# Re-timed post-attention slot tables, and the FFN layer norm on GpSimd staged through the attention output buffer

A Trainium2 kernel in raw Bass, reviewed for correctness before it was run.

## The reference

~~~python
import numpy as np
import jax
import jax.numpy as jnp
def _softmax(x, axis=-1):
    return jax.nn.softmax(x, axis=axis)
def _gelu(x):
    return jax.nn.gelu(x, approximate=True)
def _silu(x):
    return jax.nn.silu(x)
def _sigmoid(x):
    return jax.nn.sigmoid(x)
def _layernorm(x, axis=-1, eps=1e-05):
    m = jnp.mean(x, axis=axis, keepdims=True)
    v = jnp.var(x, axis=axis, keepdims=True)
    return (x - m) / jnp.sqrt(v + eps)
def _scatter_add(tgt, idx, src, axis=0):
    return tgt.at[idx].add(src)
def _segment_sum(src, seg, n):
    return jax.ops.segment_sum(src, seg, n)
kernel_name = 'mk_audio_tower_d1_tok_audfeat256_r4_fd8a9b'
def setup_inputs(seed: int=0):
    np.random.seed(seed)
    _w = jnp.asarray
    def _rec_inputs():
        import jax
        import jax.numpy as jnp
        _rk = jax.random.key(seed)
        x = 7.22013e-05 + 1.00017 * jax.random.normal(jax.random.fold_in(_rk, 1), (4, 750, 64), jnp.float32)
        return x
    x = _rec_inputs()
    def _L0_tok_setup():
        import jax, jax.numpy as jnp
        import numpy as np
        WIN = 9
        key = jax.random.key(seed)
        ks = jax.random.split(key, 4)
        N, L, C, U = (8, 1024, 64, 64)
        x = jax.random.normal(ks[0], (N, L, C), dtype=jnp.float32)
        W_qry = jax.random.normal(ks[1], (C, U), dtype=jnp.float32) * 0.05
        W_key = jax.random.normal(ks[2], (C, U), dtype=jnp.float32) * 0.05
        v = jax.random.normal(ks[3], (U,), dtype=jnp.float32) * 0.05
        b = jnp.zeros((U,), dtype=jnp.float32)
        return {'x': x, 'W_qry': W_qry, 'W_key': W_key, 'v': v, 'b': b}
    _L0_tok_all = _L0_tok_setup()
    _L0_tok_in = {k: v for k, v in _L0_tok_all.items() if k in ('W_qry', 'W_key', 'v', 'b')}
    del _L0_tok_all
    def _L0_attn_setup():
        import jax, jax.numpy as jnp
        import numpy as np
        SEQ_LEN = 512
        EMBED_DIM = 64
        BATCH = 8
        LN_EPS = 1e-05
        def _layernorm(x, g, b):
            mu = jnp.mean(x, axis=-1, keepdims=True)
            var = jnp.mean(jnp.square(x - mu), axis=-1, keepdims=True)
            return (x - mu) * jax.lax.rsqrt(var + LN_EPS) * g + b
        key = jax.random.key(seed)
        ks = jax.random.split(key, 8)
        C = EMBED_DIM
        x = jax.random.normal(ks[0], (BATCH, SEQ_LEN, C), dtype=jnp.float32)
        qkv_w = jax.random.normal(ks[1], (C, 3 * C), dtype=jnp.float32) * 0.02
        qkv_b = jnp.zeros((3 * C,), dtype=jnp.float32)
        proj_w = jax.random.normal(ks[2], (C, C), dtype=jnp.float32) * 0.02
        proj_b = jnp.zeros((C,), dtype=jnp.float32)
        ln1_g = jnp.ones((C,), dtype=jnp.float32)
        ln1_b = jnp.zeros((C,), dtype=jnp.float32)
        ln2_g = jnp.ones((C,), dtype=jnp.float32)
        ln2_b = jnp.zeros((C,), dtype=jnp.float32)
        bias_table = jax.random.truncated_normal(ks[3], -2.0, 2.0, (2 * SEQ_LEN - 1,), dtype=jnp.float32) * 0.02
        scale = jnp.asarray(1.0 / np.sqrt(C), dtype=jnp.float32)
        return {'x': x, 'ln1_g': ln1_g, 'ln1_b': ln1_b, 'qkv_w': qkv_w, 'qkv_b': qkv_b, 'bias_table': bias_table, 'scale': scale, 'proj_w': proj_w, 'proj_b': proj_b, 'ln2_g': ln2_g, 'ln2_b': ln2_b}
    _L0_attn_all = _L0_attn_setup()
    _L0_attn_in = {k: v for k, v in _L0_attn_all.items() if k in ('ln1_g', 'ln1_b', 'qkv_w', 'qkv_b', 'bias_table', 'scale', 'proj_w', 'proj_b', 'ln2_g', 'ln2_b')}
    del _L0_attn_all
    def _L0_ffn_setup():
        import jax, jax.numpy as jnp
        import numpy as np
        B, T, D, H, E = (16, 1024, 64, 128, 8)
        key = jax.random.key(seed)
        ks = jax.random.split(key, 5)
        x = jax.random.normal(ks[0], (B, T, D), dtype=jnp.float32)
        gate_w = jax.random.normal(ks[1], (D, E), dtype=jnp.float32) * 0.02
        gate_b = jnp.zeros((E,), dtype=jnp.float32)
        W1 = jax.random.normal(ks[2], (E, D, H), dtype=jnp.float32) * 0.02
        b1 = jnp.zeros((E, H), dtype=jnp.float32)
        W2 = jax.random.normal(ks[3], (E, H, D), dtype=jnp.float32) * 0.02
        b2 = jnp.zeros((E, D), dtype=jnp.float32)
        return {'x': x, 'gate_w': gate_w, 'gate_b': gate_b, 'W1': W1, 'b1': b1, 'W2': W2, 'b2': b2}
    _L0_ffn_all = _L0_ffn_setup()
    _L0_ffn_in = {k: v for k, v in _L0_ffn_all.items() if k in ('gate_w', 'gate_b', 'W1', 'b1', 'W2', 'b2')}
    del _L0_ffn_all
    return {'x': x, 'L0_tok_W_qry': _L0_tok_in['W_qry'], 'L0_tok_W_key': _L0_tok_in['W_key'], 'L0_tok_v': _L0_tok_in['v'], 'L0_tok_b': _L0_tok_in['b'], 'L0_attn_ln1_g': _L0_attn_in['ln1_g'], 'L0_attn_ln1_b': _L0_attn_in['ln1_b'], 'L0_attn_qkv_w': _L0_attn_in['qkv_w'], 'L0_attn_qkv_b': _L0_attn_in['qkv_b'], 'L0_attn_bias_table': _L0_attn_in['bias_table'], 'L0_attn_scale': _L0_attn_in['scale'], 'L0_attn_proj_w': _L0_attn_in['proj_w'], 'L0_attn_proj_b': _L0_attn_in['proj_b'], 'L0_attn_ln2_g': _L0_attn_in['ln2_g'], 'L0_attn_ln2_b': _L0_attn_in['ln2_b'], 'L0_ffn_gate_w': _L0_ffn_in['gate_w'], 'L0_ffn_gate_b': _L0_ffn_in['gate_b'], 'L0_ffn_W1': _L0_ffn_in['W1'], 'L0_ffn_b1': _L0_ffn_in['b1'], 'L0_ffn_W2': _L0_ffn_in['W2'], 'L0_ffn_b2': _L0_ffn_in['b2']}
def reference(x, L0_tok_W_qry, L0_tok_W_key, L0_tok_v, L0_tok_b, L0_attn_ln1_g, L0_attn_ln1_b, L0_attn_qkv_w, L0_attn_qkv_b, L0_attn_bias_table, L0_attn_scale, L0_attn_proj_w, L0_attn_proj_b, L0_attn_ln2_g, L0_attn_ln2_b, L0_ffn_gate_w, L0_ffn_gate_b, L0_ffn_W1, L0_ffn_b1, L0_ffn_W2, L0_ffn_b2):
    import jax
    import jax.numpy as jnp
    def _L0_tok_ref(x, W_qry, W_key, v, b):
        import jax, jax.numpy as jnp
        import numpy as np
        WIN = 9
        N, L, C = x.shape
        n_w = L - WIN + 1
        idx = jnp.arange(n_w)[:, None] + jnp.arange(WIN)[None, :]
        x_win = x[:, idx]
        x_ctr = x[:, WIN // 2:WIN // 2 + n_w]
        key = jnp.einsum('nwsc,cu->nwsu', x_win, W_key)
        qry = jnp.einsum('nwc,cu->nwu', x_ctr, W_qry)
        score = jnp.einsum('nwsu,u->nws', jnp.tanh(qry[:, :, None, :] + key + b), v)
        weight = jax.nn.softmax(score, axis=2)
        out = jnp.einsum('nwsc,nws->nwc', x_win, weight)
        return out
    def _L0_attn_ref(x, ln1_g, ln1_b, qkv_w, qkv_b, bias_table, scale, proj_w, proj_b, ln2_g, ln2_b):
        import jax, jax.numpy as jnp
        import numpy as np
        SEQ_LEN = 512
        EMBED_DIM = 64
        BATCH = 8
        LN_EPS = 1e-05
        def _layernorm(x, g, b):
            mu = jnp.mean(x, axis=-1, keepdims=True)
            var = jnp.mean(jnp.square(x - mu), axis=-1, keepdims=True)
            return (x - mu) * jax.lax.rsqrt(var + LN_EPS) * g + b
        B, N, C = x.shape
        h = _layernorm(x, ln1_g, ln1_b)
        qkv = h @ qkv_w + qkv_b
        q, k, v = jnp.split(qkv, 3, axis=-1)
        coords = jnp.arange(N)
        rel_idx = coords[None, :] - coords[:, None] + (N - 1)
        rel_bias = bias_table[rel_idx]
        attn = jnp.einsum('bnc,bmc->bnm', q, k) + rel_bias
        attn = jax.nn.softmax(attn, axis=-1) * scale
        out = jnp.einsum('bnm,bmc->bnc', attn, v)
        out = out @ proj_w + proj_b
        out = _layernorm(out, ln2_g, ln2_b)
        return out
    def _L0_ffn_ref(x, gate_w, gate_b, W1, b1, W2, b2):
        import jax, jax.numpy as jnp
        import numpy as np
        B, T, D, H, E = (16, 1024, 64, 128, 8)
        Bb, Tt, Dd = x.shape
        Ee = gate_w.shape[1]
        xf = x.reshape(-1, Dd)
        N = xf.shape[0]
        logits = xf @ gate_w + gate_b
        probs = jax.nn.softmax(logits, axis=-1)
        top2_vals, top2_idx = jax.lax.top_k(probs, 2)
        cw = jnp.zeros((N, Ee), dtype=xf.dtype).at[jnp.arange(N)[:, None], top2_idx].add(top2_vals)
        def step(acc, params):
            w1, bb1, w2, bb2, we = params
            h = jax.nn.gelu(xf @ w1 + bb1, approximate=False)
            y = h @ w2 + bb2
            return (acc + we[:, None] * y, None)
        out, _ = jax.lax.scan(step, jnp.zeros_like(xf), (W1, b1, W2, b2, cw.T))
        return out.reshape(Bb, Tt, Dd)
    h = _L0_tok_ref(x, L0_tok_W_qry, L0_tok_W_key, L0_tok_v, L0_tok_b)
    h = h + _L0_attn_ref(_layernorm(h, axis=-1), L0_attn_ln1_g, L0_attn_ln1_b, L0_attn_qkv_w, L0_attn_qkv_b, L0_attn_bias_table, L0_attn_scale, L0_attn_proj_w, L0_attn_proj_b, L0_attn_ln2_g, L0_attn_ln2_b)
    h = h + _L0_ffn_ref(_layernorm(h, axis=-1), L0_ffn_gate_w, L0_ffn_gate_b, L0_ffn_W1, L0_ffn_b1, L0_ffn_W2, L0_ffn_b2)
    return h
_drawn_inputs = setup_inputs
def setup_inputs(seed=0):
    import zlib
    import numpy as np
    out = dict(_drawn_inputs(seed))
    spreads = {'L0_tok_b': (0.0, 0.8),
     'L0_attn_ln1_g': (1.0, 0.6),
     'L0_attn_ln1_b': (0.0, 0.8),
     'L0_attn_qkv_b': (0.0, 0.41),
     'L0_attn_proj_b': (0.0, 0.1),
     'L0_attn_ln2_g': (1.0, 0.2),
     'L0_attn_ln2_b': (0.0, 0.1),
     'L0_ffn_gate_b': (0.0, 0.8),
     'L0_ffn_b1': (0.0, 0.8),
     'L0_ffn_b2': (0.0, 0.468)}
    factors = {'L0_tok_W_qry': 7.075,
     'L0_attn_qkv_w': 8.0,
     'L0_attn_bias_table': 8.0,
     'L0_attn_proj_w': 3.091,
     'L0_ffn_gate_w': 4.712,
     'L0_ffn_W1': 8.0,
     'L0_ffn_W2': 8.0}
    for name, (base, spread) in spreads.items():
        noise = np.random.default_rng([zlib.crc32(name.encode()), seed]).standard_normal(out[name].shape)
        drawn = base * np.exp(spread * noise) if base else spread * noise
        out[name] = jnp.asarray(drawn.astype(out[name].dtype))
    for name, factor in factors.items():
        out[name] = (out[name] * factor).astype(out[name].dtype)
    return out
~~~

## The kernel before

This version passed the check below.

Parts that the change does not touch are left out, as marked.

~~~python
from contextlib import ExitStack
import concourse.bass as bass
from concourse import mybir
ALU = mybir.AluOpType
ACT = mybir.ActivationFunctionType
AX = mybir.AxisListType
F32 = mybir.dt.float32
F32R = mybir.dt.float32r
B, L, C = 4, 750, 64
WIN = 9
NW = L - WIN + 1
P = 14 * WIN
NT = -(-NW // P)
NP = NT * P
HALF = NP // 2
TAIL = WIN - 1
GROUPS = NP // WIN + 1
TW = GROUPS * WIN
QKW = 776
H, E = 128, 8
EPS = 1e-5
BIG = 3.0e38
TABLE = 1023
EDGE = 96
NE = P - EDGE
LO = 32
RC = 3
MH = NW // 2
LEAD = 2 * NW - 2 - (TABLE - 1)
ZW = (NT - 1) * P + NW
GROUPS_T = P // WIN + 1
EXT = ZW + P
def at_least(eng, sem, value):
    if isinstance(value, int) and value <= 0:
        return
    eng.wait_ge(sem, value)
def by_slot(*batches):
    slots = {}
    for b, parts in enumerate(batches):
        for part, slot in enumerate(parts):
            slots.setdefault(slot, []).append((b, part))
    return slots
def audio_tower(nc, xrow, xcol, w_qry, w_key, tok_v, tok_b, ln1_g, ln1_b, qkv_w, qkv_b, rtable, scale,
                proj_w, proj_b, ln2_g, ln2_b, gate_w, gate_b, w1, b1, w2, b2, out):
    with ExitStack() as ctx:
        def sb(name, shape, dt=F32):
            return ctx.enter_context(nc.sbuf_tensor(name, shape, dt))
        def sem(name):
            return ctx.enter_context(nc.semaphore(name))
        ps = ctx.enter_context(nc.psum_tensor("ps", [128, 8, 512], F32))
        table_ext = nc.dram_tensor("table_ext", (EXT,), F32)
# ... lines 52 to 112 left out
        st2, st3 = sb("st2", [P, NT, 6]), sb("st3", [P, NT, 6])
        ln2, ln3 = sb("ln2", [P, 8, NT]), sb("ln3", [P, 8, NT])
        h1 = xr[0:P, :, :, :, :].rearrange("p j i h c -> p (j i h c)")\
            .rearrange("p (b i c) -> p b i c", b=B, c=C)
        n3 = [n1[:, n % 2, :, :, :] for n in range(B)]
        pt = sb("pt", [P, 6, NT, E])
        pm = sb("pm", [P, 4, NT])
# ... lines 120 to 127 left out
        RG, RH = 5, 6
# ... lines 129 to 134 left out
        HI_DVE = (2, 5)
# ... lines 136 to 141 left out
        prep_dve, prep_mm, prep_act, prep_pool = sem("prep_dve"), sem("prep_mm"), sem("prep_act"), sem("prep_pool")
        qk_mm, k_ev, q_ev = sem("qk_mm"), sem("k_ev"), sem("q_ev")
        sum_dve, sum_pool, tanh_h, tanh_f, tl_dve, tl_pool, f_mm = (
            sem("sum_dve"), sem("sum_pool"), sem("tanh_h"), sem("tanh_f"), sem("tl_dve"), sem("tl_pool"),
            sem("f_mm"))
        smax_chain, shifted, wexp, aw_done = sem("smax_chain"), sem("shifted"), sem("wexp"), sem("aw_done")
        f_copied, fT_mm, h0_off, s2_pow, s3_pow, s2_done, v9_blank = (
            sem("f_copied"), sem("fT_mm"), sem("h0_off"), sem("s2_pow"), sem("s3_pow"), sem("s2_done"),
            sem("v9_blank"))
        n3T_mm, lg_mm, lg_read, cwT_mm, b2_mm = sem("n3T_mm"), sem("lg_mm"), sem("lg_read"), sem("cwT_mm"), sem("b2_mm")
        n1_even, n1_odd = sem("n1_even"), sem("n1_odd")
        awT_mm, awT_ev, tok_mm, ln1_chain, h0_out, ln1_var, ln1_pow, n1_done = (
            sem("awT_mm"), sem("awT_ev"), sem("tok_mm"), sem("ln1_chain"), sem("h0_out"), sem("ln1_var"),
            sem("ln1_pow"), sem("n1_done"))
        hT_mm, hS_h, hS_l, k_mm, kS_h, kS_l, v_mm, v_h, v_l = (
            sem("hT_mm"), sem("hS_h"), sem("hS_l"), sem("k_mm"), sem("kS_h"), sem("kS_l"), sem("v_mm"),
            sem("v_h"), sem("v_l"))
        q_mm, q_h, q_l, s_mm, s_max, p_done = (sem("q_mm"), sem("q_h"), sem("q_l"), sem("s_mm"),
                                               sem("s_max"), sem("p_done"))
        pT_mm, pT_hi, pT_lo, pv_mm = sem("pT_mm"), sem("pT_hi"), sem("pT_lo"), sem("pv_mm")
        rinv_done, o_read, o_bias, var2, h1_done, var3, n3_done = (
            sem("rinv_done"), sem("o_read"), sem("o_bias"), sem("var2"), sem("h1_done"), sem("var3"),
            sem("n3_done"))
        pool_chain, post_dve, post_mm, nS_h, nS_l, lg_shift, lg_exp, cw_done, cw_h, cw_l, base_done = (
            sem("pool_chain"), sem("post_dve"), sem("post_mm"), sem("nS_h"), sem("nS_l"), sem("lg_shift"),
            sem("lg_exp"), sem("cw_done"), sem("cw_h"), sem("cw_l"), sem("base_done"))
        up_mm, cb_mm, gelu_done, gw_done, gh_act, gh_dve, gl_pool, gl_dve, down_mm = (
            sem("up_mm"), sem("cb_mm"), sem("gelu_done"), sem("gw_done"), sem("gh_act"), sem("gh_dve"),
            sem("gl_pool"), sem("gl_dve"), sem("down_mm"))
        y_copied, yT_mm, y_add, y_sum = sem("y_copied"), sem("yT_mm"), sem("y_add"), sem("y_sum")
        TOKW, ATTW, FFNW = 8 * 16, 12 * 16, 13 * 16
        REST = L - (NT - 1) * P
        KCH = 2 * (WIN // RC)
        KC = 2 * B * E
        block = ctx.enter_context(nc.Block())
        S0 = B * NT
        def x(*slots):
            return tuple(S0 + n for n in slots)
        PE_POST = by_slot((13, 14, 15, 20.5, 21.5, 23), (19, 20, 21) + x(5, 7, 9), x(11, 13, 15, 24, 26, 30),
                          x(28, 32, 34, 43, 45, 47))
        ACT_POST = by_slot((13, 14, 16, 21, 22), (19, 20, 22) + x(6, 8), x(12, 14, 18, 25, 27),
                           x(29, 33, 37, 44, 46, 13, 14, 15, 22, 23, 24))
        DVE_POST = by_slot((7, 8, 8, 8, 8, 10, 11, 11, 11, 11, 14, 15, 16, 16, 16) + (17,) * 4 + (18,) * 4 + (19,) * 4
                           + (20,) * 4 + (22, 23, S0 + 1),
                           (13, 14, 14, 14, 14, 16, 17, 17, 17, 17, 20, 21, 22, 22, 22) + (23,) * 4
                           + x(0) * 3 + x(1) * 3 + x(2) * 3 + x(3) * 3 + x(6, 8, 10),
                           (19, 20, 20, 20, 20, 23) + x(0, 0, 0, 0, 12, 14, 16, 16, 17, 18, 18)
                           + x(19) * 4 + x(20) * 4 + x(21) * 4 + x(22, 22, 25, 27, 31),
                           x(8, 9, 9, 9, 9, 17, 18, 18, 18, 18, 29, 33, 35, 35, 36, 37, 37)
                           + x(38) * 4 + x(39) * 4 + x(40) * 4 + x(41, 41, 44, 46, 48))
        POOL_POST = by_slot((), (), (0, 0, 0, 0) + x(0, 0, 0, 0), x(5, 9, 9, 14, 18))
        assert all(sum(p[0] == b for ps in DVE_POST.values() for p in ps) == 34 for b in range(B))
        def halves(bank, rows=128):
            return ps[0:rows, bank:bank + 2, 0:HALF]
        def cols(t):
            return t.rearrange("p (h n) -> p h n", h=2)
        def n_dve(k):
            return k // E * len(HI_DVE) + sum(e < k % E for e in HI_DVE)
        @block.sync
        def _(sp):
            def col(t):
                return t.rearrange("(c a) -> c a", a=1)
            sp.wait_ge(pad_set, 1)
            sp.dma_start(xT[:, 0, 0:L], xcol[0]).then_inc(x_in[0], 16)
            sp.wait_ge(blank_set, 1)
            for hf in range(2):
                rows = slice(C * hf, C * hf + C)
                sp.dma_start(wk2[rows, rows], w_key).then_inc(tokw_in, 16)
                sp.dma_start(wq2[rows, rows], w_qry).then_inc(tokw_in, 16)
                sp.dma_start(tokb[rows, :], col(tok_b)).then_inc(tokw_in, 16)
                sp.dma_start(v2[rows, hf:hf + 1], col(tok_v)).then_inc(tokw_in, 16)
            sp.dma_start(xT[:, 1, 0:L], xcol[1]).then_inc(x_in[1], 16)
            for hf in range(2):
                rows = slice(C * hf, C * hf + C)
                sp.dma_start(gcol[rows, :], col(ln1_g)).then_inc(attw_in, 16)
                sp.dma_start(bcol[rows, :], col(ln1_b)).then_inc(attw_in, 16)
                for n in range(2):
                    sp.dma_start(qkb[rows, n:n + 1], col(qkv_b[C * n:C * n + C])).then_inc(attw_in, 16)
                sp.dma_start(wqkv[rows, :], qkv_w).then_inc(attw_in, 16)
            sp.dma_start(bvc[:, :], col(qkv_b[2 * C:3 * C])).then_inc(attw_in, 16)
            sp.dma_start(wproj[:, :], proj_w).then_inc(attw_in, 16)
            sp.wait_ge(pad_set, 2)
            for b in range(B):
                j, hf = b // 2, b % 2
                sp.dma_start(xr[0:P, j, 0:NT - 1, hf, :],
                             xrow[b, 0:(NT - 1) * P, :].rearrange("(i p) c -> p i c", p=P)).then_inc(xrow_in, 16)
                sp.dma_start(xr[0:REST, j, NT - 1, hf, :], xrow[b, (NT - 1) * P:L, :]).then_inc(xrow_in, 16)
            sp.dma_start(scalec[:, :], bass.AP(scale.tensor, 0, [[0, 128], [1, 1]])).then_inc(ffnw_in, 16)
            sp.dma_start(bass.AP(table_ext, 0, [[1, LEAD], [1, 1]]),
# ... lines 231 to 238 left out
            for hf in range(2):
                rows = slice(C * hf, C * hf + C)
                sp.dma_start(gatew[rows, :], gate_w).then_inc(ffnw_in, 16)
                sp.dma_start(w1s[rows, :, :], w1.rearrange("e c h -> c e h")).then_inc(ffnw_in, 16)
            sp.dma_start(b1s[:, :], b1).then_inc(ffnw_in, 16)
            sp.dma_start(w2s[:, :, :], w2.rearrange("e h c -> h e c")).then_inc(ffnw_in, 16)
# ... lines 245 to 253 left out
        def add_window(eng, k, r):
# ... lines 255 to 257 left out
            return eng.tensor_tensor(ts[:, k % 2, r, :].rearrange("p (g i) -> p g i", i=WIN), q,
                                     key.to_broadcast([128, GROUPS, WIN]), ALU.add)
        def low_part(eng, k, r):
            return eng.tensor_tensor(tl[:, k % 2, r, 0:TW], ts[:, k % 2, r, :], f32(th[:, k % 2, r, 0:TW]),
                                     ALU.subtract)
        RP = RC - 1
        @block.gpsimd
        def _(pool):
# ... lines 266 to 302 left out
                    low_part(nc.gpsimd, k - 1, RP).then_inc(tl_pool, 1)
            def split(hi, lo, src, after=None):
                nc.gpsimd.tensor_copy(hi, src).then_inc(prep_pool, 1)
                n[0] += 1
                pool.wait_ge(prep_pool, n[0])
                nc.gpsimd.tensor_tensor(lo, src, f32(hi), ALU.subtract)
            n = [1]
            pool.wait_ge(const_set, 1)
            for j in range(2):
                pool.wait_ge(ln1_var, j + 1)
                nc.gpsimd.tensor_tensor(ln[:, 5, :], ln[:, 4, :], half_neg[:, :], ALU.pow).then_inc(ln1_pow, 1)
                pool.wait_ge(ln1_pow, 2 * j + 1)
                nc.gpsimd.tensor_tensor(ln[:, 6, :], ln[:, 0, :], ln[:, 5, :], ALU.mult).then_inc(ln1_pow, 1)
                if j == 0:
                    pool.wait_ge(ffnw_in, FFNW)
                    split(gate_h[:, :], gate_l[:, :], gatew[:, :])
                    split(b2_h[:, :], b2_l[:, :], b2s[:, :])
                    split(w2_hl[:, :, 0, :], w2_hl[:, :, 1, :], w2s[:, :, :])
            for half in (slice(0, E // 2), slice(E // 2, E)):
                split(w1_h[:, half, :], w1_l[:, half, :], w1s[:, half, :])
            nc.gpsimd.memset(f32(cwS[:, :]), 0.0).then_inc(prep_pool, 1)
            pool.wait_ge(n1_even, 2)
            pool.wait_ge(n1_odd, 2)
            for b in range(B):
                nc.gpsimd.tensor_tensor(h0[:, b, :, :], h0[:, b, :, :], b2b[:, :, :].to_broadcast([P, NT, C]),
                                        ALU.add).then_inc(h0_off, 1)
            pool.wait_ge(h0_off, B)
            links = [0]
            def link(ins):
                links[0] += 1
                ins.then_inc(pool_chain, 1)
                pool.wait_ge(pool_chain, links[0])
            def post(b, part):
                def wide(t):
                    return t[:, :, :].to_broadcast([P, NT, C])
                def rows(t):
                    return t.unsqueeze(2).to_broadcast([P, NT, C])
                o = ob[:, b % 2, :, :]
                once, again = n3[b][:, :, 0, :], n3[b][:, :, 1, :]
                if part == 0:
                    pool.wait_ge(o_read, 2 * b + 2)
                    link(nc.gpsimd.tensor_tensor(o, o, ol[:, b % 2, :, :], ALU.add))
                    nc.gpsimd.tensor_tensor(o, o, wide(projb), ALU.add).then_inc(o_bias, 1)
                if part == 1:
                    pool.wait_ge(var2, b + 1)
                    link(nc.gpsimd.tensor_tensor(ln2[:, 5, :], ln2[:, 4, :], half_neg[:, 0:NT], ALU.pow))
                    nc.gpsimd.tensor_tensor(ln2[:, 6, :], ln2[:, 0, :], ln2[:, 5, :], ALU.mult).then_inc(s2_pow, 1)
                if part == 2 and b < B - 1:
                    pool.wait_ge(s2_pow, b + 1)
                    link(nc.gpsimd.tensor_tensor(o, o, rows(ln2[:, 5, :]), ALU.mult))
                    link(nc.gpsimd.tensor_tensor(o, o, rows(ln2[:, 6, :]), ALU.add))
                if part == 3:
                    if b == B - 1:
                        pool.wait_ge(s2_done, 1)
                    link(nc.gpsimd.tensor_tensor(o, o, wide(g2b), ALU.mult))
                    nc.gpsimd.tensor_tensor(h1[:, b, :, :], o, h0[:, b, :, :], ALU.add).then_inc(h1_done, 1)
                if part == 4:
                    pool.wait_ge(var3, b + 1)
                    link(nc.gpsimd.tensor_tensor(ln3[:, 5, :], ln3[:, 4, :], half_neg[:, 0:NT], ALU.pow))
                    nc.gpsimd.tensor_tensor(ln3[:, 6, :], ln3[:, 0, :], ln3[:, 5, :], ALU.mult).then_inc(s3_pow, 1)
                if part == 5:
                    pool.wait_ge(s3_pow, b + 1)
                    at_least(pool, n3T_mm, 2 * (b - 1))
                    link(nc.gpsimd.tensor_tensor(once, h1[:, b, :, :], rows(ln3[:, 5, :]), ALU.mult))
                if part == 6:
                    link(nc.gpsimd.tensor_tensor(once, once, rows(ln3[:, 6, :]), ALU.add))
                if part == 7:
                    nc.gpsimd.tensor_copy(again, once).then_inc(n3_done, 1)
            for b, parts in ((0, (0, 1, 2, 3)), (1, (0,)), (0, (4, 5, 6, 7)), (1, (1, 2, 3)), (2, (0,)),
                             (1, (4, 5, 6, 7)), (2, (1, 2, 3))):
                for part in parts:
                    post(b, part)
            for k in range(KC):
                for b, part in POOL_POST.get(S0 + k, ()):
                    post(b, part)
                if k < KC and k % E not in HI_DVE:
                    pool.wait_ge(gh_act, k + 1 - n_dve(k + 1))
                    at_least(pool, down_mm, k - RH + 1)
                    nc.gpsimd.tensor_tensor(gl[:, k % RH, :], gw[:, k % RG, :], f32(gh[:, k % RH, :]),
                                            ALU.subtract).then_inc(gl_pool, 1)
        @block.vector
        def _(dve):
            nc.vector.memset(xT[:, :, L:NP], 0.0).then_inc(pad_set, 1)
            nc.vector.memset(xr[EDGE:128, :, NT - 1, :, :], 0.0).then_inc(pad_set, 1)
            nc.vector.memset(b2s[:, :], 0.0).then_inc(b2_blank, 1)
            nc.vector.memset(f32(v9[:, :, :, :, :]), 0.0)
            for j in range(2):
                nc.vector.memset(qbuf[:, j, 0:4], 0.0)
                nc.vector.memset(qbuf[:, j, 4 + NP:QKW], 0.0)
                if j == 1:
                    nc.vector.memset(kbuf[:, j, NP:QKW], 0.0)
            nc.vector.memset(awE[:, :, :, 0:EDGE], 0.0)
            nc.vector.memset(kbuf[:, 0, NP:QKW], 0.0).then_inc(edge_set, 1)
            dve.wait_ge(edge_set, 1)
            dve.wait_ge(tokw_in, TOKW)
            nine = [128, WIN, 2]
            v_high, v_low = (bass.AP(v9, 2 * n, [[4 * WIN * WIN, 128], [4 * WIN + 4, WIN], [1, 2]]) for n in range(2))
            nc.vector.tensor_copy(v_high, v2[:, :].unsqueeze(1).to_broadcast(nine)).then_inc(prep_dve, 1)
            dve.wait_ge(prep_dve, 1)
            nc.vector.tensor_tensor(v_low, v2[:, :].unsqueeze(1).to_broadcast(nine), f32(v_high),
                                    ALU.subtract).then_inc(prep_dve, 1)
            def queries(j):
                dve.wait_ge(qk_mm, j + 1)
                nc.vector.tensor_scalar(cols(qbuf[:, j, 4:4 + NP]), halves(6), tokb[:, 0:1], None,
                                        ALU.add).then_inc(q_ev, 1)
            def weights():
                dve.wait_ge(attw_in, ATTW)
                w = wqkv[:, 0:2 * C].rearrange("p (n c) -> p n c", n=2).unsqueeze(2).to_broadcast([128, 2, 2, C])
                nc.vector.tensor_scalar(wqk[:, :, :, :], w, gcol[:, 0:1], None, ALU.mult).then_inc(prep_dve, 1)
                dve.wait_ge(prep_dve, 3)
                flat_w = wqk[:, :, :, :].rearrange("p n d c -> p n (d c)")
# ... lines 414 to 417 left out
            def weights_out():
                dve.wait_ge(prep_mm, 3)
                dve.wait_ge(prep_act, 1)
                nc.vector.tensor_tensor(qkc[:, :], ps[:, 6, 0:2], qkb[:, :], ALU.add).then_inc(prep_dve, 1)
                nc.vector.tensor_tensor(tvc[:, :], ps[0:C, 6, 2:3], bvc[:, :], ALU.add).then_inc(prep_dve, 1)
            def values_folded():
                dve.wait_ge(prep_mm, 4)
                dve.wait_ge(ffnw_in, FFNW)
                nc.vector.tensor_scalar(wvp[:, :], ps[:, 6, 128:128 + C], gcol[:, 0:1], scalec[:, 0:1], ALU.mult,
                                        ALU.mult).then_inc(prep_dve, 1)
                dve.wait_ge(prep_dve, 8)
                nc.vector.tensor_copy(wvp_h[:, :], wvp[:, :]).then_inc(prep_dve, 1)
                dve.wait_ge(prep_dve, 9)
                nc.vector.tensor_tensor(wvp_l[:, :], wvp[:, :], f32(wvp_h[:, :]), ALU.subtract).then_inc(prep_dve, 1)
                nc.vector.scalar_tensor_tensor(out=projb[:, 0, :], in0=ps[0:P, 6, 256:256 + C],
                                               scalar=scalec[0:P, 0:1], in1=projb[:, 0, :], op0=ALU.mult,
                                               op1=ALU.add).then_inc(prep_dve, 1)
            def window_softmax(j):
                f = ps[0:P, 4 + j, 0:NT * WIN * 4].rearrange("p (i r l h) -> p i r l h", r=WIN, l=2, h=2)
                e = es[:, j, :, :].rearrange("p (h i) r -> p h i r", h=2)
                dve.wait_ge(fT_mm, j + 1)
                for h in range(2):
                    ins = nc.vector.tensor_reduce(e[:, h, :, :], f[:, :, :, :, h], AX.X, ALU.add)
                ins.then_inc(smax_chain, 1)
                dve.wait_ge(smax_chain, 4 * j + 1)
                nc.vector.tensor_reduce(mx[:, j, :], es[:, j, :, :], AX.X, ALU.max).then_inc(smax_chain, 1)
                dve.wait_ge(smax_chain, 4 * j + 2)
                nc.vector.tensor_tensor(es[:, j, :, :], es[:, j, :, :],
                                        mx[:, j, :].unsqueeze(2).to_broadcast([P, 2 * NT, WIN]),
                                        ALU.subtract).then_inc(shifted, 1)
            def window_weights(j):
# ... lines 449 to 453 left out
                for h in range(2):
                    ins = nc.vector.tensor_tensor(
                        aw[:, NT * h:NT * h + NT, :].rearrange("p t (g r) -> p t g r", r=WIN),
                        es[:, j, NT * h:NT * h + NT, :].unsqueeze(2).to_broadcast([P, NT, GROUPS_T, WIN]),
                        band[:, :, :].unsqueeze(1).to_broadcast([P, NT, GROUPS_T, WIN]), ALU.mult)
                    ins.then_inc(aw_done, 1)
                nc.vector.tensor_reduce(mx[:, j, :], es[:, j, :, :], AX.X, ALU.add).then_inc(smax_chain, 1)
                dve.wait_ge(smax_chain, 4 * j + 3)
                nc.vector.reciprocal(rs[:, j, :], mx[:, j, :]).then_inc(smax_chain, 1)
# ... lines 463 to 493 left out
            def row_moments(part, chain, src, stats, w, var_scale, eps):
# ... lines 495 to 497 left out
                if part == 1:
                    nc.vector.tensor_tensor(w[:, 7, :], stats[:, :, 1], stats[:, :, 4], ALU.add)
                    nc.vector.tensor_tensor(w[:, 2, :], stats[:, :, 2], stats[:, :, 5], ALU.add)
                    ins = nc.vector.tensor_tensor(w[:, 1, :], stats[:, :, 1], stats[:, :, 4], ALU.subtract)
                if part == 2:
                    nc.vector.tensor_scalar(w[:, 0, :], w[:, 7, :], -0.5, None, ALU.mult)
                    ins = nc.vector.tensor_tensor(w[:, 3, :], w[:, 1, :], w[:, 1, :], ALU.mult)
                if part == 3:
                    ins = nc.vector.scalar_tensor_tensor(out=w[:, 3, :], in0=w[:, 3, :], scalar=C / 4.0,
                                                         in1=w[:, 2, :], op0=ALU.mult, op1=ALU.add)
                if part == 4:
                    return nc.vector.tensor_scalar(w[:, 4, :], w[:, 3, :], var_scale, eps, ALU.mult, ALU.add)
                return chain(ins)
            lc = [0]
# ... lines 512 to 515 left out
            def first_norm(j):
                for hf in range(2):
                    b = 2 * j + hf
                    dve.wait_ge(tok_mm, b + 1)
                    o = ps[0:P, hf, 0:NT * C].rearrange("p (i c) -> p i c", c=C)
                    r = rs[:, j, NT * hf:NT * hf + NT].unsqueeze(2).to_broadcast([P, NT, C])
                    nc.vector.tensor_tensor(h0[:, b, :, :], o, r, ALU.mult).then_inc(h0_out, 1)
                dve.wait_ge(h0_out, 2 * j + 2)
                if j == 1:
                    dve.wait_ge(n1_odd, 1)
                rows = h0[:, 2 * j:2 * j + 2, :, :].rearrange("p b i c -> p (b i) c")
                for part in range(5):
                    ins = row_moments(part, ln1_link, rows, st, ln, (1.0 + EPS) / C, EPS * EPS)
                ins.then_inc(ln1_var, 1)
            def row_split(b):
# ... lines 531 to 534 left out
            def first_splits(b):
                dve.wait_ge(kS_h, b + 1)
                nc.vector.scalar_tensor_tensor(out=cols(kS[C:128, b, :]), in0=ps[C:128, 2:4, 0:HALF],
                                               scalar=qkc[C:128, 1:2], in1=cols(f32(kS[C:128, b, :])),
                                               op0=ALU.add, op1=ALU.subtract).then_inc(kS_l, 1)
                dve.wait_ge(q_h, b + 1)
                nc.vector.scalar_tensor_tensor(out=cols(qL[b]), in0=halves(0), scalar=qkc[:, 0:1],
                                               in1=cols(f32(qH[:, b, :])), op0=ALU.add,
                                               op1=ALU.subtract).then_inc(q_l, 1)
                dve.wait_ge(v_h, b + 1)
                v = ps[0:P, 4 + 2 * (b % 2), 0:NT * C].rearrange("p (i c) -> p i c", c=C)
                nc.vector.tensor_tensor(v_hl[:, b, :, 1, :], v, f32(v_hl[:, b, :, 0, :]), ALU.subtract).then_inc(v_l, 1)
            def normalize(b):
# ... lines 548 to 550 left out
                for i in range(NT):
                    ins = nc.vector.tensor_scalar(n1[:, 0, i, :, :], h0[:, b, i, :].unsqueeze(1).to_broadcast([P, 2, C]),
                                                  ln[:, 5, i:i + 1], ln[:, 6, i:i + 1], ALU.mult, ALU.add)
                ins.then_inc(n1_even, 1)
            window_weights(1)
            first_norm(0)
            normalize(0)
            row_split(0)
            row_split(1)
            first_norm(1)
            first_splits(0)
            normalize(2)
            row_split(2)
            first_splits(1)
            row_split(3)
            first_splits(2)
            first_splits(3)
            dve.wait_ge(hankel_in, 16)
            dve.wait_ge(prep_dve, 11)
            def scores(n):
                i = n % NT
                dve.wait_ge(s_mm, n + 1)
                at_least(dve, p_done, n - 1)
                bias = bass.AP(hankel, P * i + NW - 1, [[ZW, P], [-MH, 2], [-1, MH]])
                s = bass.AP(ps, 2 * (i % 2) * 512, [[8 * 512, P], [513, 2], [1, MH]])
                nc.vector.tensor_tensor_reduce(
                    out=sc[:, i % 2, :].rearrange("p (h m) -> p h m", h=2), in0=s, in1=bias, scale=-1.0, scalar=BIG,
                    op0=ALU.add, op1=ALU.min, accum_out=nmax[:, i % 2:i % 2 + 1]).then_inc(s_max, 1)
            def probs_low(n):
                i = n
                at_least(dve, pv_mm, n - 1)
                for h in range(2):
                    dve.wait_ge(pT_hi, 2 * n + h + 1)
                    c = slice(HALF * h, HALF * h + HALF)
                    nc.vector.tensor_tensor(pT_l[:, i % 2, c], ps[0:P, 4 + h, 0:HALF], f32(pT_h[:, i % 2, c]),
                                            ALU.subtract).then_inc(pT_lo, 1)
            def attention_out(n):
                b, g = n // 2, n % 2
                tiles = slice(3 * g, 3 * g + 3)
                dve.wait_ge(p_done, 3 * n + 3)
                nc.vector.reciprocal(rinv[:, tiles], rsum[:, tiles]).then_inc(rinv_done, 1)
                dve.wait_ge(rinv_done, n + 1)
                dve.wait_ge(pv_mm, 3 * n + 3)
                at_least(dve, h1_done, b - 1)
                o = ps[0:P, 6, 0:3 * 2 * C].rearrange("p (i l c) -> p i l c", l=2, c=C)
                r = rinv[:, tiles].unsqueeze(2).to_broadcast([P, 3, C])
                nc.vector.tensor_tensor(ob[:, b % 2, tiles, :], o[:, :, 0, :], r, ALU.mult)
                nc.vector.tensor_tensor(ol[:, b % 2, tiles, :], o[:, :, 1, :], r, ALU.mult).then_inc(o_read, 1)
            links = [0]
            def post(b, part):
                def link(ins):
                    links[0] += 1
                    return ins.then_inc(post_dve, 1)
                def wide(t):
                    return t.unsqueeze(2).to_broadcast([P, NT, E])
                lg, eq, p, s1, s2 = (pt[:, n, :, :] for n in range(5))
                top, total, inv, first = (pm[:, n, :] for n in range(4))
                rk = rank[:, :].unsqueeze(1).to_broadcast([P, NT, E])
                def pick(step, src, sel):
                    if step == 0:
                        link(nc.vector.tensor_reduce(top, src, AX.X, ALU.max))
                    if step == 1:
                        link(nc.vector.tensor_tensor(eq, src, wide(top), ALU.is_equal))
                    if step == 2:
                        link(nc.vector.tensor_tensor(eq, eq, rk, ALU.mult))
                    if step == 3:
                        link(nc.vector.tensor_reduce(first, eq, AX.X, ALU.max))
                    if step == 4:
                        link(nc.vector.tensor_tensor(sel, eq, wide(first), ALU.is_equal))
                at_least(dve, post_dve, links[0])
                if part < 5:
                    if part == 0:
                        dve.wait_ge(o_bias, b + 1)
                    ins = row_moments(part, link, ob[:, b % 2, :, :], st2, ln2, 1.0 / C, EPS)
                    if part == 4:
                        ins.then_inc(var2, 1)
                elif part < 10:
                    if part == 5:
                        dve.wait_ge(h1_done, b + 1)
                    ins = row_moments(part - 5, link, h1[:, b, :, :], st3, ln3, 1.0 / C, EPS)
                    if part == 9:
                        ins.then_inc(var3, 1)
# ... lines 633 to 638 left out
                elif part == 12:
                    dve.wait_ge(lg_mm, b + 1)
                    nc.vector.tensor_tensor(lg, ps[0:P, 7, 0:NT * E].rearrange("p (i e) -> p i e", e=E),
                                            gateb[:, :, :].to_broadcast([P, NT, E]), ALU.add).then_inc(lg_read, 1)
                elif part == 13:
                    dve.wait_ge(lg_read, b + 1)
                    link(nc.vector.tensor_reduce(top, lg, AX.X, ALU.max))
                elif part == 14:
                    nc.vector.tensor_tensor(lg, lg, wide(top), ALU.subtract).then_inc(lg_shift, 1)
                elif part == 15:
                    dve.wait_ge(lg_exp, b + 1)
                    link(nc.vector.tensor_reduce(total, lg, AX.X, ALU.add))
                elif part == 16:
                    link(nc.vector.reciprocal(inv, total))
                elif part == 17:
                    link(nc.vector.tensor_tensor(p, lg, wide(inv), ALU.mult))
                elif part < 23:
                    pick(part - 18, p, s1)
                elif part == 23:
                    link(nc.vector.scalar_tensor_tensor(out=lg, in0=s1, scalar=-2.0, in1=p, op0=ALU.mult, op1=ALU.add))
                elif part < 29:
                    pick(part - 24, lg, s2)
                elif part == 29:
                    link(nc.vector.tensor_tensor(s1, s1, s2, ALU.add))
                elif part == 30:
                    nc.vector.tensor_tensor(cws[:, :, :], s1, p, ALU.mult).then_inc(cw_done, 1)
                elif part < 33:
                    h = part - 31
# ... lines 667 to 670 left out
                else:
                    dve.wait_ge(b2_mm, b + 1)
                    nc.vector.tensor_tensor(h1[:, b, :, :], ps[0:P, 7, 0:NT * C].rearrange("p (i c) -> p i c", c=C),
                                            h1[:, b, :, :], ALU.add).then_inc(base_done, 1)
            scores(0)
            scores(1)
            for n in range(B * NT):
                if n >= 3 and n % 3 == 0:
                    attention_out(n // 3 - 1)
                for b, part in DVE_POST.get(n, ()):
                    post(b, part)
                probs_low(n)
# ... lines 683 to 685 left out
            def y_down(n):
# ... lines 687 to 689 left out
                y = ps[0:P, 6, 0:3 * 128].rearrange("p (t l c) -> p t l c", l=2, c=C)
                nc.vector.tensor_tensor(yo[:, b, tiles, :], y[:, :, 0, :], h1[:, b, tiles, :], ALU.add).then_inc(y_add, 1)
                dve.wait_ge(y_add, n + 1)
                nc.vector.tensor_tensor(yo[:, b, tiles, :], y[:, :, 1, :], yo[:, b, tiles, :], ALU.add).then_inc(y_sum, 1)
            for k in range(KC + 1):
                for b, part in DVE_POST.get(S0 + k, ()):
                    post(b, part)
                if k < KC:
# ... lines 698 to 700 left out
                    nc.vector.tensor_tensor(gw[:, k % RG, :], ge[:, k % RG, :], ps[:, 2 + k % 2, 0:HALF],
                                            ALU.mult).then_inc(gw_done, 1)
                m = k - 1
                if m >= 0 and m % E in HI_DVE:
# ... lines 705 to 719 left out
        def _(act):
# ... lines 721 to 759 left out
            def normalize(b):
# ... lines 761 to 763 left out
                for i in range(NT):
                    n = NT * hf + i
                    ins = nc.scalar.activation(n1[:, hf, i, :, :], h0[:, b, i, :].unsqueeze(1).to_broadcast([P, 2, C]),
                                               ACT.Identity, bias=ln[:, 6, n:n + 1], scale=ln[:, 5, n:n + 1])
                ins.then_inc(n1_odd, 1)
# ... lines 769 to 811 left out
            def post(b, part):
# ... lines 813 to 819 left out
                if part >= 8:
                    act.wait_ge(s3_pow, b + 1)
                    at_least(act, n3T_mm, 2 * (b - 1))
                    for i in range(2 * (part - 8), 2 * (part - 8) + 2):
                        ins = nc.scalar.activation(n3[b][:, i, :, :], h1[:, b, i, :].unsqueeze(1).to_broadcast([P, 2, C]),
                                                   ACT.Identity, bias=ln3[:, 6, i:i + 1], scale=ln3[:, 5, i:i + 1])
                    if part == 10:
                        ins.then_inc(n3_done, 1)
                if part < 2:
                    h = part
# ... lines 830 to 843 left out
            for n in range(B * NT):
                probs_high(n)
                if n + 1 < B * NT:
                    probs(n + 1)
                for b, part in ACT_POST.get(n, ()):
                    post(b, part)
            HI_LAG = 2
            for k in range(KC + HI_LAG):
                for b, part in ACT_POST.get(S0 + k, ()):
                    post(b, part)
                if k < KC:
# ... lines 855 to 867 left out
        def _(pe):
# ... lines 869 to 894 left out
            def value_weights():
                pe.wait_ge(prep_act, 1)
                pe.wait_ge(prep_dve, 7)
                for half in (slice(0, C), slice(C, 128)):
                    ins = mm(ps[half, 6, 128:128 + C], wvt[:, :], wproj[:, :], start=True, stop=True)
                mm(ps[0:P, 6, 256:256 + C], tvc[:, 0:1].to_broadcast([C, P]), wproj[:, :],
                   start=True, stop=True).then_inc(prep_mm, 1)
            def window_scores(k):
# ... lines 903 to 1046 left out
            def post(b, step):
# ... lines 1048 to 1052 left out
                if step < 2:
                    pe.wait_ge(n3_done, b + 1)
                    for i in range(3):
                        ins = tp(ps[:, 7, P * i:P * i + P],
                                 n3[b][:, 3 * step + i, :, :].rearrange("p d c -> p (d c)"), ident[0:P, 0:P])
                    ins.then_inc(n3T_mm, 1)
                elif step == 2:
# ... lines 1060 to 1079 left out
            for n in range(B * NT):
                probs_up(n)
                if n + 2 < B * NT:
                    scores(n + 2)
                for b, step in PE_POST.get(n - 0.5, ()):
                    post(b, step)
                values(n)
                for b, step in PE_POST.get(n, ()):
                    post(b, step)
            def up(k):
# ... lines 1090 to 1115 left out
            LAG = 5
            for k in range(KC + LAG):
# ... lines 1118 to 1121 left out
                if k < KC:
                    up(k)
                for b, step in PE_POST.get(S0 + k, ()):
                    post(b, step)
                if k >= LAG:
# ... lines 1127 to 1130 left out
_INS = ['x', 'x_columns', 'L0_tok_W_qry', 'L0_tok_W_key', 'L0_tok_v', 'L0_tok_b', 'L0_attn_ln1_g', 'L0_attn_ln1_b',
# ... lines 1132 to 1134 left out
def kernel(**inputs):
# ... lines 1136 to 1140 left out
    for name in _INS:
# ... lines 1142 to 1152 left out
        args.append(nc.dram_tensor(f"in_{name}", a.shape, mybir.dt.from_np(a.dtype), kind="ExternalInput").ap())
    args.append(nc.dram_tensor("out_0", (B, NW, C), F32, kind="ExternalOutput").ap())
# ... lines 1155 to 1158 left out
~~~

## The change

The change shortens the GpSimd part of the layer norm before the FFN. The scaled rows go into the spent half of `ob`, and one broadcast add then writes both copies in `n3[b]`, which removes the separate copy and one chained step. Since `ob` now lives longer, `attention_out` waits on `n3_done` instead of `h1_done` before reusing it. The post-attention steps of batches 0 and 1 move about one slot later on TensorE, ScalarE and VectorE, so that each engine meets its input closer to when it is ready.

~~~diff
--- before.py
+++ after.py
@@ -176,21 +176,21 @@
         block = ctx.enter_context(nc.Block())
         S0 = B * NT
         def x(*slots):
             return tuple(S0 + n for n in slots)
-        PE_POST = by_slot((13, 14, 15, 20.5, 21.5, 23), (19, 20, 21) + x(5, 7, 9), x(11, 13, 15, 24, 26, 30),
+        PE_POST = by_slot((13.5, 14.5, 15.5, 20.5, 21.5, 23), (19.5, 20, 21) + x(5, 7, 9), x(11, 13, 15, 24, 26, 30),
                           x(28, 32, 34, 43, 45, 47))
-        ACT_POST = by_slot((13, 14, 16, 21, 22), (19, 20, 22) + x(6, 8), x(12, 14, 18, 25, 27),
+        ACT_POST = by_slot((14, 15, 17, 21, 22), (20, 21, 22) + x(6, 8), x(12, 14, 18, 25, 27),
                            x(29, 33, 37, 44, 46, 13, 14, 15, 22, 23, 24))
-        DVE_POST = by_slot((7, 8, 8, 8, 8, 10, 11, 11, 11, 11, 14, 15, 16, 16, 16) + (17,) * 4 + (18,) * 4 + (19,) * 4
-                           + (20,) * 4 + (22, 23, S0 + 1),
-                           (13, 14, 14, 14, 14, 16, 17, 17, 17, 17, 20, 21, 22, 22, 22) + (23,) * 4
+        DVE_POST = by_slot((7, 8, 8, 8, 8, 10, 11, 11, 11, 11, 15, 16, 17, 17, 17) + (18,) * 5 + (19,) * 5 + (20,) * 6
+                           + (22, 23, S0 + 1),
+                           (13, 14, 14, 14, 14, 16, 17, 17, 17, 17, 21, 22, 22, 22, 22) + (23,) * 4
                            + x(0) * 3 + x(1) * 3 + x(2) * 3 + x(3) * 3 + x(6, 8, 10),
                            (19, 20, 20, 20, 20, 23) + x(0, 0, 0, 0, 12, 14, 16, 16, 17, 18, 18)
                            + x(19) * 4 + x(20) * 4 + x(21) * 4 + x(22, 22, 25, 27, 31),
                            x(8, 9, 9, 9, 9, 17, 18, 18, 18, 18, 29, 33, 35, 35, 36, 37, 37)
                            + x(38) * 4 + x(39) * 4 + x(40) * 4 + x(41, 41, 44, 46, 48))
-        POOL_POST = by_slot((), (), (0, 0, 0, 0) + x(0, 0, 0, 0), x(5, 9, 9, 14, 18))
+        POOL_POST = by_slot((), (), (0, 0, 0, 0) + x(0, 0, 0), x(5, 9, 9, 14, 18))
         assert all(sum(p[0] == b for ps in DVE_POST.values() for p in ps) == 34 for b in range(B))
         def halves(bank, rows=128):
             return ps[0:rows, bank:bank + 2, 0:HALF]
         def cols(t):
@@ -337,9 +337,8 @@
                     return t[:, :, :].to_broadcast([P, NT, C])
                 def rows(t):
                     return t.unsqueeze(2).to_broadcast([P, NT, C])
                 o = ob[:, b % 2, :, :]
-                once, again = n3[b][:, :, 0, :], n3[b][:, :, 1, :]
                 if part == 0:
                     pool.wait_ge(o_read, 2 * b + 2)
                     link(nc.gpsimd.tensor_tensor(o, o, ol[:, b % 2, :, :], ALU.add))
                     nc.gpsimd.tensor_tensor(o, o, wide(projb), ALU.add).then_inc(o_bias, 1)
@@ -361,16 +360,17 @@
                     link(nc.gpsimd.tensor_tensor(ln3[:, 5, :], ln3[:, 4, :], half_neg[:, 0:NT], ALU.pow))
                     nc.gpsimd.tensor_tensor(ln3[:, 6, :], ln3[:, 0, :], ln3[:, 5, :], ALU.mult).then_inc(s3_pow, 1)
                 if part == 5:
                     pool.wait_ge(s3_pow, b + 1)
+                    link(nc.gpsimd.tensor_tensor(o, h1[:, b, :, :], rows(ln3[:, 5, :]), ALU.mult))
+                if part == 6:
                     at_least(pool, n3T_mm, 2 * (b - 1))
-                    link(nc.gpsimd.tensor_tensor(once, h1[:, b, :, :], rows(ln3[:, 5, :]), ALU.mult))
-                if part == 6:
-                    link(nc.gpsimd.tensor_tensor(once, once, rows(ln3[:, 6, :]), ALU.add))
-                if part == 7:
-                    nc.gpsimd.tensor_copy(again, once).then_inc(n3_done, 1)
-            for b, parts in ((0, (0, 1, 2, 3)), (1, (0,)), (0, (4, 5, 6, 7)), (1, (1, 2, 3)), (2, (0,)),
-                             (1, (4, 5, 6, 7)), (2, (1, 2, 3))):
+                    twice = [P, NT, 2, C]
+                    nc.gpsimd.tensor_tensor(n3[b], o.unsqueeze(2).to_broadcast(twice),
+                                            ln3[:, 6, :].unsqueeze(2).unsqueeze(3).to_broadcast(twice),
+                                            ALU.add).then_inc(n3_done, 1)
+            for b, parts in ((0, (0, 1, 2, 3)), (1, (0,)), (0, (4, 5, 6)), (1, (1, 2, 3)), (2, (0,)),
+                             (1, (4, 5, 6)), (2, (1, 2, 3))):
                 for part in parts:
                     post(b, part)
             for k in range(KC):
                 for b, part in POOL_POST.get(S0 + k, ()):
@@ -590,9 +590,9 @@
                 dve.wait_ge(p_done, 3 * n + 3)
                 nc.vector.reciprocal(rinv[:, tiles], rsum[:, tiles]).then_inc(rinv_done, 1)
                 dve.wait_ge(rinv_done, n + 1)
                 dve.wait_ge(pv_mm, 3 * n + 3)
-                at_least(dve, h1_done, b - 1)
+                at_least(dve, n3_done, b - 1)
                 o = ps[0:P, 6, 0:3 * 2 * C].rearrange("p (i l c) -> p i l c", l=2, c=C)
                 r = rinv[:, tiles].unsqueeze(2).to_broadcast([P, 3, C])
                 nc.vector.tensor_tensor(ob[:, b % 2, tiles, :], o[:, :, 0, :], r, ALU.mult)
                 nc.vector.tensor_tensor(ol[:, b % 2, tiles, :], o[:, :, 1, :], r, ALU.mult).then_inc(o_read, 1)
~~~

## The check

The check is the build for the chip, then a run in the instruction-level simulator with its race detector on. The run must end, and the outputs must be finite and agree with the reference within bounds. The ways it can end:

A. it passes
B. a data race: two accesses to the same memory (SBUF, PSUM or DRAM) that nothing orders, a PSUM bank conflict among them
C. a semaphore race: a wait that different increments can meet, or an increment or clear that is not ordered with a wait and can change what the wait sees
D. deadlock or hang: instructions wait on each other for ever, whether the build finds the cycle, the simulator stops, or the run times out
E. NaN or inf turns up in an output or on the way
F. wrong values: finite, but they differ from the reference by more than the check allows
G. a read of memory that was never written or still holds another tile's data, or an access out of bounds
H. the build refuses the kernel: no space, an operand or instruction that the hardware rules do not allow, or a check of the builder such as low-precision accumulation
I. the chip stops the program with an error

## The review, before the run

**Slot tables, greatest risk.** `by_slot` appends batch 0 before batch 1 within a slot, so equal slots have a fixed program order. The new orders near the end of attention are:

- TensorE: (1,0)@19.5, (1,1)@20, (0,3)@20.5, (1,2)@21, (0,4)@21.5.
- ScalarE: (1,0)@20, then slot 21 holds (0,3) and then (1,1), then (0,4) and (1,2)@22.
- VectorE: (1,10)@21, then slot 22 holds (0,31) and then (1,11) to (1,14), then (0,32)@23.

TensorE step 1 of batch 1 transposes `n3` into `ps[:, 7, P * i:P * i + P]`. ScalarE part 1 and VectorE part 11 read it, signalling `nS_h` and `nS_l`. TensorE step 3 of batch 0 makes the transposed combine weights (`cwT_mm`), which ScalarE part 3 and VectorE part 31 read.

The visible post steps (transposes, logits, b2 product) all use bank 7. The attention phase visibly uses banks 0–3 for scores, 4–5 for pT and 6 for pv. Step 3 therefore almost surely writes bank 7 too. It must then wait until (1,1) has been read: `nS_h >= 4` and `nS_l >= 4`. Those wait lines are omitted. Nothing else visible supplied that order in the earlier passing version: `cw_done` comes from VectorE slot 20, and `p_done` 22 is raised before ScalarE's posts of slot 20.

With that wait the new order closes a cycle:

- ScalarE (0,3) waits for `cwT_mm >= 1`.
- TensorE (0,3) waits for `nS_h >= 4`.
- The fourth `nS_h` comes from ScalarE (1,1), behind (0,3) in the same slot.

VectorE has the same inversion, since (0,31) now precedes (1,11). Before the change, ScalarE had (1,1)@20 and (0,3)@21, and VectorE had (1,11)@21 and (0,31)@22. Both agreed with TensorE.

If step 3 had no such wait, it could overwrite bank 7 before it was read. The Trainium skill's PSUM page also makes a TensorE write beside another engine's read in one bank and quadrant a collision.

**Earlier slots.** Batch 0 is consistent: TensorE 13.5/14.5/15.5, ScalarE 14/15/17, VectorE 15/16/17. TensorE at 14.5 needs VectorE slot 15, whose `attention_out(4)` needs from TensorE only `values(14)`, already issued.

**`ob` reuse.** Part 5 overwrites `o` after part 3 read it. `var3` orders this, because VectorE computes `var3` only after `h1_done`. Part 5 is linked before part 6 reads `o`. `attention_out` for batch 2 needs `n3_done >= 1` at slot 15, and for batch 3 `n3_done >= 2` at slot 21. These waits cover the last reads by batches 0 and 1.

**Can the new waits block?** GpSimd reaches (0,6) after `o_read >= 4` (slot 12) and `var3 >= 1` (slot 11). It reaches (1,6) after `o_read >= 6` (slot 18) and `var3 >= 2` (slot 17). Both precede the waits, so there is no cycle here.

**`n3` reuse.** Part 6 holds `at_least(pool, n3T_mm, 2 * (b - 1))` before its write. Batch 2 waits for both transposes of batch 0. Moving the wait from part 5 is right, as part 5 no longer touches `n3`.

**Counts.** VectorE batch 0 has 10+5+5+5+6+3 = 34 parts; batch 1 has 15+4+12+3 = 34. GpSimd batch 2 now has seven parts, and no call still names part 7. `n3_done` gets one increment per batch; ScalarE's, for batch 3, follows `s3_pow >= 4`.

**`ln3`.** Part 6 is no longer linked, but later linked GpSimd work precedes the next part 4. VectorE's next `ln3` writes wait for a later `h1_done`.

**Shapes and numerics.** Output and inputs are `[P, NT, 2, C]`, three free dimensions, all fp32. The arithmetic is the same multiply and add, and `ob` is initialised.

Least trust: slot 21 of `ACT_POST` and slot 22 of `DVE_POST` against TensorE's 20 and 20.5.

A 10%, B 5%, C 1%, D 80%, E 0.5%, F 1.5%, G 1%, H 1%, I 0%.

Forecast: D.

## The result

The version deadlocked.

~~~text
DeadlockException: Deadlock detected!
simulate(): machine quiescent with 9 timeline(s) still parked — deadlock:
  core 0 I-105: parked on SemWait { wait: SyncWait { sync_type: semaphore, id: 205, ant_name: Some("y_sum"), wait_mode: sem_ge_imm, wait_value: Some(2), wait_reg: None }, receive_overhead_ns: 0 }
  core 0 I-1065: parked on SemWait { wait: SyncWait { sync_type: semaphore, id: 190, ant_name: Some("cw_h"), wait_mode: sem_ge_imm, wait_value: Some(1), wait_reg: None }, receive_overhead_ns: 7 }
  core 0 I-1067: parked on DeviceAcquire { device: Engine { engine: DVE, component: WAIT_STAGE }, role: OTHER, parts: DeviceParts { mask: 65535, mode: 0 } }
  core 0 I-1974: parked on SemWait { wait: SyncWait { sync_type: semaphore, id: 144, ant_name: Some("cwT_mm"), wait_mode: sem_ge_imm, wait_value: Some(1), wait_reg: None }, receive_overhead_ns: 4 }
  core 0 I-295: parked on SemWait { wait: SyncWait { sync_type: semaphore, id: 180, ant_name: Some("var3"), wait_mode: sem_ge_imm, wait_value: Some(3), wait_reg: None }, receive_overhead_ns: 35 }
  core 0 I-297: parked on DeviceAcquire { device: Engine { engine: Pool, component: WAIT_STAGE }, role: OTHER, parts: DeviceParts { mask: 65535, mode: 0 } }
  core 0 I-299: parked on DeviceAcquire { device: Engine { engine: Pool, component: WAIT_STAGE }, role: OTHER, parts: DeviceParts { mask: 65535, mode: 0 } }
  core 0 I-301: parked on DeviceAcquire { device: Engine { engine: Pool, component: WAIT_STAGE }, role: OTHER, parts: DeviceParts { mask: 65535, mode: 0 } }
  core 0 I-3429: parked on SemWait { wait: SyncWait { sync_type: semaphore, id: 186, ant_name: Some("nS_l"), wait_mode: sem_ge_imm, wait_value: Some(4), wait_reg: None }, receive_overhead_ns: 12 }
  Core 0: ACT waits for PE, PE waits for DVE, DVE waits for ACT.
  Core 0: ACT is stuck at I-1974 (EventSemaphore, just before kernel.py:841): cwT_mm (Sem144) is 0 and must be >= 1. PE I-3432 (Matmult, kernel.py:1070) would add 1, but comes 3 instructions after I-3429, where PE is stuck; 7 more instructions would add to it.
  Core 0: PE is stuck at I-3429 (EventSemaphore, just before kernel.py:1070): nS_l (Sem186) is 3 and must be >= 4. DVE I-1068 (TensorTensor, kernel.py:637) would add 1, but comes 2 instructions after I-1065, where DVE is stuck; 4 more instructions would add to it.
  Core 0: DVE is stuck at I-1065 (TensorTensor, kernel.py:669): cw_h (Sem190) is 0 and must be >= 1. ACT I-1975 (Activation, kernel.py:841) would add 1, but comes 1 instruction after I-1974, where ACT is stuck; 7 more instructions would add to it.
[cut]
~~~

## The repair

A later version passed the same check. Against the failing version:

~~~diff
--- before.py
+++ after.py
@@ -171,25 +171,25 @@
         y_copied, yT_mm, y_add, y_sum = sem("y_copied"), sem("yT_mm"), sem("y_add"), sem("y_sum")
         TOKW, ATTW, FFNW = 8 * 16, 12 * 16, 13 * 16
         REST = L - (NT - 1) * P
         KCH = 2 * (WIN // RC)
         KC = 2 * B * E
         block = ctx.enter_context(nc.Block())
         S0 = B * NT
         def x(*slots):
             return tuple(S0 + n for n in slots)
-        PE_POST = by_slot((13.5, 14.5, 15.5, 20.5, 21.5, 23), (19.5, 20, 21) + x(5, 7, 9), x(11, 13, 15, 24, 26, 30),
+        PE_POST = by_slot((13.5, 14.5, 15.5, 20.5, 21.5, 23), (19, 20, 21) + x(5, 7, 9), x(11, 13, 15, 24, 26, 30),
                           x(28, 32, 34, 43, 45, 47))
-        ACT_POST = by_slot((14, 15, 17, 21, 22), (20, 21, 22) + x(6, 8), x(12, 14, 18, 25, 27),
+        ACT_POST = by_slot((14, 15, 17, 21, 22), (19, 20, 22) + x(6, 8), x(12, 14, 18, 25, 27),
                            x(29, 33, 37, 44, 46, 13, 14, 15, 22, 23, 24))
         DVE_POST = by_slot((7, 8, 8, 8, 8, 10, 11, 11, 11, 11, 15, 16, 17, 17, 17) + (18,) * 5 + (19,) * 5 + (20,) * 6
                            + (22, 23, S0 + 1),
-                           (13, 14, 14, 14, 14, 16, 17, 17, 17, 17, 21, 22, 22, 22, 22) + (23,) * 4
+                           (13, 14, 14, 14, 14, 16, 17, 17, 17, 17, 20, 21, 22, 22, 22) + (23,) * 4
                            + x(0) * 3 + x(1) * 3 + x(2) * 3 + x(3) * 3 + x(6, 8, 10),
                            (19, 20, 20, 20, 20, 23) + x(0, 0, 0, 0, 12, 14, 16, 16, 17, 18, 18)
                            + x(19) * 4 + x(20) * 4 + x(21) * 4 + x(22, 22, 25, 27, 31),
                            x(8, 9, 9, 9, 9, 17, 18, 18, 18, 18, 29, 33, 35, 35, 36, 37, 37)
                            + x(38) * 4 + x(39) * 4 + x(40) * 4 + x(41, 41, 44, 46, 48))
         POOL_POST = by_slot((), (), (0, 0, 0, 0) + x(0, 0, 0), x(5, 9, 9, 14, 18))
         assert all(sum(p[0] == b for ps in DVE_POST.values() for p in ps) == 34 for b in range(B))
         def halves(bank, rows=128):
             return ps[0:rows, bank:bank + 2, 0:HALF]
~~~

## Which parts matter

Each of these was run through the same check:

- only the part of the repair at lines 180 to 182 (from `PE_POST = by_slot((13.5, 14.5, 15.5, 20.5, 21.5, 23), (19.5, 20, 21) +`) of the failing version: deadlocked, as before
- only the part of the repair at lines 186 to 186 (from `(13, 14, 14, 14, 14, 16, 17, 17, 17, 17, 21, 22, 22, 22, 22) + (23,) *`) of the failing version: deadlocked, as before

## Why

The fault is in the batch 1 rows of `ACT_POST` and `DVE_POST`, as they now fall against the batch 0 rows. `by_slot` appends batch 0 before batch 1, so two steps that share a slot run in that order.

Places in code order in the failing version, as (batch, part):

- TensorE: (1,0) at 19.5, (1,1) at 20, (0,3) at 20.5. The step at 20.5 runs in trip 21, before `values(21)`.
- ScalarE: (1,0) at 20. Slot 21 holds (0,3) and then (1,1).
- VectorE: (1,10) at 21. Slot 22 holds (0,31) and then (1,11).

TensorE therefore puts batch 1's second half before batch 0's combine weights. The other two engines have the opposite order.

The report follows from this:

- TensorE stands at I-3429, ahead of I-3432, which would first raise `cwT_mm`. It waits for `nS_l` to reach 4 and finds 3; (1,10) gave the third.
- VectorE stands at I-1065 (`kernel.py:669`), which lies in parts 31 and 32 and wants `cw_h` 1, so it is (0,31). I-1068 (`kernel.py:637`) would give the fourth `nS_l`. It comes later in the same stream and is (1,11).
- ScalarE stands at I-1974, waiting for `cwT_mm` 1. Its next instruction, I-1975, would give the `cw_h` that VectorE wants.

So ScalarE waits for TensorE, TensorE for VectorE, and VectorE for ScalarE. GpSimd's wait for `var3` 3 is (2,4) in the first trip of its last loop. Sync's wait for `y_sum` is further downstream. Both are consequences.

The version before had ScalarE (1,1) at 20 and (0,3) at 21, and VectorE (1,11) at 21 and (0,31) at 22. Both agreed with TensorE.

The repair gives batch 1 those places back. The runs of its parts agree with the ScalarE and VectorE inversions each being enough for a deadlock:

- With only lines 180 to 182, ScalarE is right, but VectorE still has (0,31) before (1,11). The reported cycle stays whole, and the run deadlocked.
- With only line 186, VectorE has (1,11) at 21 and (0,31) at 22, but ScalarE still has (0,3) before (1,1). That run deadlocked too. The likely link is that (1,11) subtracts a high part that ScalarE (1,1) must write first, as `first_splits` waits for `kS_h` before its low part. The wait in part 11 is left out above, so this is inferred.

Together the parts cure the cause: all three engines then meet (1,1) or (1,11) before (0,3) or (0,31). No wait was removed and no check silenced.

TensorE's move from 19.5 to 19 does not change its order against (0,3), and the moves of (1,0) and (1,10) do not touch the inverted pairs. By the orders shown, moving ScalarE (1,1) from 21 to 20 and VectorE (1,11) from 22 to 21 would be enough to undo both inversions (not run).

The GpSimd rework has nothing to do with it. The repair keeps the staging through `ob`, the merged part 6, the `n3_done` wait and the later batch 0 slots. GpSimd's stand at (2,4) also shows that it had passed (1,6).

Not settled: the reason for TensorE's wait on `nS_l` 4. Reuse of bank 7 fits, but the output of step 3 is left out. The exact cycle in the line 186 run is not printed either.

## On a chip

The same hang is to be expected on a chip: each increment that is wanted stands behind a wait in its own engine's stream, and the engines synchronize only through semaphores, so no one of the three waits can be met. The Trainium skill's "Debugging Trainium Hangs" gives unsatisfiable semaphore waits as a cause of kernel hangs, with `NRT_TIMEOUT` or status 1204 as the outcome. This rests on that page and the instruction order; no run on a chip is shown.

## The review in hindsight

The review named the cause and the letter. The deciding step was to list, per engine, the place of each batch 0 and batch 1 step with the tie rule of `by_slot`, and to see that ScalarE's slot 21 and VectorE's slot 22 reverse TensorE's 20 and 20.5.

The second sound step was the inference of a wait it could not see. It reasoned that step 3 "must then wait until (1,1) has been read: `nS_h >= 4` and `nS_l >= 4`" and noted that nothing else visible in the earlier version supplied that order. The tool shows the `nS_l` half of it.

One difference: the cycle it spelled out joins ScalarE and TensorE through `nS_h`, while the reported one also takes in VectorE, through `nS_l` and `cw_h`. It called VectorE "the same inversion" without following that path. The run of lines 180 to 182 alone shows that a fix of the TensorE and ScalarE rows that left VectorE as it was would not have done. The second cycle could have been inferred from the tables and from `first_splits`, where a low part waits for its high part: (0,31) would then need `cw_h` from ScalarE (0,3), and (1,11) stands behind (0,31).

## What to carry to other kernels

When steps of two batches are interleaved by hand-written slot tables, list the order of every cross-batch pair on each engine, ties within a slot included, and compare the lists after any move. A pair that one engine runs in one order and another in the reverse can close a cycle as soon as a wait ties the two batches together, for example over a shared buffer. Check every engine in the chain: here mending ScalarE's order without VectorE's, or VectorE's without ScalarE's, still deadlocked.
